# Feature attention, a quantised MX feed-forward layer and an FP4 feed-forward layer

A Trainium2 kernel in raw Bass, and a series of changes to it. Each change is traced through the code, then its result is given.

The kernel runs an attention layer, a feed-forward layer with MX-quantised weights and one with FP4 weights, handing activations on through the DRAM tensors `x1` and `x2`. In each block every engine used there gets its own stream, and `run_pipeline` runs the stage functions over the items with a lag per stage, so different items are in flight at once. Buffers are halved or ringed by `slot`, and the PSUM banks `pG` and `pU` of the FP4 layer alternate by the parity of `use`. Order between and within engines comes from counting semaphores: `then_inc` on the producing instruction, `wait_item` or `wait_slot` in front of the consumer. Most matmuls go through `split_matmul`, which works on float32r high and low parts and adds three of the four products.

## The inputs

The reference program's inputs, by name, type and shape:

~~~text
x: float32 [16, 256, 512]
ctx_2048: float32 [16, 256, 512]
g_xattn: float32 [2]
g_ffn: float32 [2]
L0_ffn_gate_w: float32 [2048, 512]
L0_ffn_up_w: float32 [2048, 512]
L0_ffn_down_w: float32 [512, 2048]
L1_xattn_decay: float32 []
L1_xattn_W_in: float32 [512, 512]
L1_xattn_b_in: float32 [512]
L1_xattn_W_out: float32 [512, 512]
L1_xattn_b_out: float32 [512]
L1_xattn_gamma: float32 [512]
L1_xattn_beta: float32 [512]
L1_ffn_gate_up_packed: int32 [2816, 64]
L1_ffn_gate_up_scales: float16 [4, 2816]
L1_ffn_down_packed: int32 [512, 176]
L1_ffn_down_scales: float16 [11, 512]
~~~

## The kernel

This version passes the check below. Parts that the changes do not touch are left out, as marked.

~~~python
from contextlib import ExitStack
import concourse.bass as bass
from concourse import mybir
from concourse.alu_op_type import AluOpType as ALU
F32 = mybir.dt.float32
F32R = mybir.dt.float32r
F16 = mybir.dt.float16
I32 = mybir.dt.int32
ACT = mybir.ActivationFunctionType
AX = mybir.AxisListType
P = 128
LN_EPS = 1e-5
RMS_EPS = 1e-6
BLOCK = 32
FP8_MAX = 448.0
SCALE_MIN = 1e-30
EXPONENT = 0x7F800000
HALF_BIT = 0x00400000
HIHI_HILO_LOHI = ((0, 0), (0, 1), (1, 0))
def run_pipeline(loop, n_items, unroll, peel, stages):
    most = max(lag for lag, _ in stages)
    start = most + peel
# ... lines 23 to 34 left out
                tick(t, base)
    for t in range(start + rounds * unroll, n_items + most):
        tick(t, None)
def wait_item(eng, sem, n, back=0, per=1, of=None):
    if isinstance(n, int) and n < back:
        return
    eng.wait_ge(sem, (n - back) * per + (per if of is None else of + 1))
def wait_slot(eng, sem, n, slot, slots, dmas=1):
    eng.wait_ge(sem, (n - slot % slots) * (16 * dmas // slots) + 16 * dmas)
def own_wait(eng, passed):
    eng.sem_inc(passed, 1)
class Memory:
    def __init__(self, nc, ctx):
        self.nc, self.ctx = nc, ctx
    def sbuf(self, name, shape, dtype=F32):
        return self.ctx.enter_context(self.nc.sbuf_tensor(name, shape, dtype))
    def psum(self, name, shape=(P, 512)):
        return self.ctx.enter_context(self.nc.psum_tensor(name, list(shape), F32))
    def sem(self, name):
        return self.ctx.enter_context(self.nc.semaphore(name))
    def sems(self, name, n):
        return [self.sem(f"{name}{i}") for i in range(n)]
def split_matmul(pe, out, stationary, moving, first, last):
    for n, (a, b) in enumerate(HIHI_HILO_LOHI):
        mm = pe.matmul(out, stationary[a], moving[b], start=first and n == 0, stop=last and n == 2)
    return mm
def attend(nc, io, shared):
    B, S, D = io["x"].shape
    ST, DB = S // P, D // P
    U = 4
    SCALE = float(D) ** -0.5
    with ExitStack() as ctx:
        m = Memory(nc, ctx)
        X = m.sbuf("x_tiles", [P, U, ST, D])
        C = m.sbuf("ctx_tiles", [P, 2, ST, D])
        CT = m.sbuf("ctx_transposed", [P, 2, DB, S])
        Q = m.sbuf("q", [P, 2, ST, D])
# ... lines 72 to 74 left out
        E = m.sbuf("exps", [P, 2, D])
# ... lines 76 to 106 left out
        weights_psum, weights_ready = m.sem("weights_psum"), m.sem("weights_ready")
        stats_ready, mv_ready, veps_ready = m.sem("stats_ready"), m.sem("mv_ready"), m.sem("veps_ready")
        rstd_ready, q_ready = m.sem("rstd_ready"), m.sem("q_ready")
        qhi_ready, qlo_ready = m.sem("qhi_ready"), m.sem("qlo_ready")
        khi_ready, klo_ready = m.sem("khi_ready"), m.sem("klo_ready")
        scores_ready, nmax_ready, bias_ready = m.sem("scores_ready"), m.sem("nmax_ready"), m.sem("bias_ready")
        exps_ready, ehi_ready, elo_ready = m.sem("exps_ready"), m.sem("ehi_ready"), m.sem("elo_ready")
        rz_ready, vhi_ready, v_ready = m.sem("rz_ready"), m.sem("vhi_ready"), m.sem("v_ready")
        out_ready, out_added = m.sem("out_ready"), m.sem("out_added")
        const_order = m.sem("const_order")
# ... lines 117 to 124 left out
        CONSTS = 7
        @block.sync
        def _(sp):
            def load_x(n, slot):
                sp.dma_start(X[:, slot], x_in[n]).then_inc(x_loaded[slot], 16)
            def load_ctx(n, slot):
                sp.dma_start(C[:, slot % 2], c_in[n]).then_inc(c_loaded[slot % 2], 16)
                sp.dma_start(CT[:, slot % 2], ct_in[n]).then_inc(c_loaded[slot % 2], 16)
            def const(dst, src):
                sp.dma_start(dst, src).then_inc(consts_loaded, 16)
            def next_ctx(n, slot):
                wait_item(sp, scores_ready, n, per=DB)
                own_wait(sp, shared["passed_sp"])
                wait_item(sp, v_ready, n)
                own_wait(sp, shared["passed_sp"])
                load_ctx(n + 2, slot)
            def store_x(n, slot):
                wait_item(sp, out_added, n, per=ST)
                sp.dma_start(x_out[n], X[:, slot]).then_inc(x_stored[slot], 16)
            def next_x(n, slot):
                wait_slot(sp, x_stored[slot], n, slot, U)
                load_x(n + U, slot)
            load_x(0, 0)
            load_ctx(0, 0)
# ... lines 149 to 175 left out
        def _(pool):
            pool.memset(ident[:], 0.0).then_inc(const_order, 1)
            pool.memset(shared["minus_half"][:], -0.5).then_inc(const_order, 1)
            pool.memset(ones[:], 1.0).then_inc(const_order, 1)
            pool.wait_ge(const_order, 3)
            pool.affine_select(out=ident[:], in_=ident[:], compare_op=ALU.not_equal, fill=1.0,
                               base=0, pattern=[[-1, P]], channel_multiplier=1).then_inc(const_order, 1)
            def rstd_of(n, slot):
                h = slot % 2
                wait_item(pool, mv_ready, n, per=ST)
                wait_item(pool, q_ready, n, back=2, per=ST)
                own_wait(pool, shared["passed_pool"])
                pool.tensor_scalar(veps[:, h], mv[:, h, :, 1], LN_EPS, None, ALU.add).then_inc(veps_ready, 1)
                wait_item(pool, veps_ready, n)
                pool.tensor_tensor(rstd[:, h], veps[:, h], shared["minus_half"][:, 0:ST],
                                   ALU.pow).then_inc(rstd_ready, 1)
            def k_lo(n, slot):
                h = slot % 2
                wait_item(pool, khi_ready, n)
                pool.tensor_tensor(Kp[1][:, h], C[:, h], Kp[0][:, h].bitcast(F32), ALU.subtract)\
                    .then_inc(klo_ready, 1)
# ... lines 197 to 204 left out
        def _(act):
# ... lines 206 to 208 left out
            def k_hi(n, slot):
                h = slot % 2
                wait_slot(act, c_loaded[h], n, slot, 2, dmas=2)
                wait_item(act, scores_ready, n, back=2, per=DB)
                act.activation(Kp[0][:, h], C[:, h], ACT.Copy).then_inc(khi_ready, 1)
            def q_hi(n, slot):
                h = slot % 2
                wait_item(act, q_ready, n, per=ST)
                wait_item(act, scores_ready, n, back=2, per=DB)
                act.activation(Qp[0][:, h], Q[:, h], ACT.Copy).then_inc(qhi_ready, 1)
            def exps(n, slot):
                h = slot % 2
                wait_item(act, out_ready, n, back=2, per=ST)
                for e in range(DB):
                    wait_item(act, bias_ready, n, per=DB, of=e)
                    if e >= 2:
                        wait_item(act, elo_ready, n, per=DB, of=e - 2)
                    else:
                        wait_item(act, elo_ready, n, back=1, per=DB, of=e + DB - 2)
                    act.activation(E[:, e % 2], pS[e][:], ACT.Exp, bias=bias[:, h, e:e + 1], scale=SCALE,
# ... lines 229 to 233 left out
        def _(dve):
# ... lines 235 to 241 left out
            def norm_stats(n, slot):
                h = slot % 2
                wait_slot(dve, x_loaded[slot], n, slot, U)
                for t in range(ST):
                    dve.bn_stats(stats[:, h, t], X[:, slot, t]).then_inc(stats_ready, 1)
                wait_item(dve, rstd_ready, n, back=2)
                wait_item(dve, q_ready, n, back=2, per=ST)
                for t in range(ST):
                    wait_item(dve, stats_ready, n, per=ST, of=t)
                    own_wait(dve, shared["passed_dve"])
                    dve.bn_aggr(mv[:, h, t], stats[:, h, t]).then_inc(mv_ready, 1)
            def norm(n, slot):
                h = slot % 2
                wait_item(dve, rstd_ready, n)
                wait_item(dve, qlo_ready, n, back=2)
                for t in range(ST):
                    dve.tensor_scalar(Q[:, h, t], X[:, slot, t], mv[:, h, t, 0:1], rstd[:, h, t:t + 1],
                                      ALU.subtract, ALU.mult).then_inc(q_ready, 1)
            def q_lo(n, slot):
# ... lines 261 to 264 left out
            def maxima(n, slot):
                h = slot % 2
                for e in range(DB):
                    wait_item(dve, scores_ready, n, per=DB, of=e)
                    dve.tensor_reduce(nmax[:, h, e:e + 1], pS[e][:], AX.X, ALU.max, negate=True)\
                        .then_inc(nmax_ready, 1)
                    wait_item(dve, nmax_ready, n, per=DB, of=e)
                    dve.tensor_scalar(bias[:, h, e:e + 1], nmax[:, h, e:e + 1], SCALE, None, ALU.mult)\
                        .then_inc(bias_ready, 1)
            def scale_v(n, slot):
                h = slot % 2
                wait_item(dve, out_ready, n, back=2, per=ST)
                for e in range(DB):
                    wait_item(dve, exps_ready, n, per=DB, of=e)
                    wait_item(dve, ehi_ready, n, per=DB, of=e)
                    dve.reciprocal(rz[:, h, e:e + 1], zsum[:, h, e:e + 1]).then_inc(rz_ready, 1)
                    wait_item(dve, rz_ready, n, per=DB, of=e)
                    dve.tensor_scalar(Vp[0][:, h, e], CT[:, h, e], rz[:, h, e:e + 1], None, ALU.mult)\
                        .then_inc(vhi_ready, 1)
                    wait_item(dve, vhi_ready, n, per=DB, of=e)
                    last = dve.scalar_tensor_tensor(out=Vp[1][:, h, e], in0=CT[:, h, e], scalar=rz[:, h, e:e + 1],
                                                    in1=Vp[0][:, h, e].bitcast(F32), op0=ALU.mult, op1=ALU.subtract)
                last.then_inc(v_ready, 1)
            def add_out(n, slot):
                for t in range(ST):
# ... lines 290 to 306 left out
        def _(pe):
# ... lines 308 to 314 left out
            def scores(n, slot):
                h = slot % 2
                wait_slot(pe, c_loaded[h], n, slot, 2, dmas=2)
                for e in range(DB):
                    for t in range(ST):
                        pe.matmul(pC[:, e * B + n:e * B + n + 1] if isinstance(n, int) else pC[:, bass.ds(n + e * B, 1)],
                                  C[:, h, t, e * P:(e + 1) * P], wcol[:, t:t + 1], start=t == 0, stop=t == ST - 1)
                wait_item(pe, klo_ready, n)
                wait_item(pe, qlo_ready, n)
                for e in range(DB):
                    wait_item(pe, exps_ready, n, back=1, per=DB, of=e)
                    for t in range(ST):
                        mm = split_matmul(pe, pS[e][:], [k[:, h, t, e * P:(e + 1) * P] for k in Kp],
                                          [q[:, h, t] for q in Qp], t == 0, t == ST - 1)
                    mm.then_inc(scores_ready, 1)
            def out(n, slot):
                h = slot % 2
                wait_item(pe, v_ready, n)
                for t in range(ST):
                    wait_item(pe, out_added, n, back=1, per=ST, of=t)
# ... lines 335 to 348 left out
            for e in range(DB):
                pe.matmul(pO[0][0:B, :], states[:, e], WoutT[:, e], start=e == 0, stop=False)
            pe.matmul(pO[0][0:B, :], ones[0:1, 0:B], bout[:], start=False, stop=True).then_inc(summary_psum, 1)
def mx_front(dve, order, first, src, V, M, scale, rinv, ready):
    blocks = src.rearrange("p (k i) -> p k i", i=BLOCK)
# ... lines 354 to 368 left out
MX_STEPS = 6
def mx_weights(nc, io, shared, W):
    (Gp, Dp) = W
    F, D = io["down_w"].shape[1], io["down_w"].shape[0]
    NG = 2 * F // P
    DT = D // P
    ND = DT * F // 512
    U, KB = 4, 512 // P
    with ExitStack() as ctx:
        m = Memory(nc, ctx)
        L = m.sbuf("w_tiles", [P, U, 512])
        V = m.sbuf("w_quantised", [P, 2, 512])
        M = m.sbuf("w_rounders", [P, 2, 512])
# ... lines 382 to 400 left out
        def _(sp):
            for first, count, _ in passes:
                def load(n, slot, first=first):
                    wait_item(sp, w_front, n + first, back=U)
                    sp.dma_start(L[:, slot], source(first, n, slot)).then_inc(w_loaded[slot], 16)
                run_pipeline(sp.Fori, count, U, U, [(0, load)])
        @block.vector
        def _(dve):
            for first, count, place in passes:
                def quantise(n, slot, first=first):
                    i, h = n + first, slot % 2
                    wait_slot(dve, w_loaded[slot], i, slot, U)
                    wait_item(dve, w_turned, i, back=2)
                    wait_item(dve, w_deq, i, back=2)
                    mx_front(dve, w_order, i * MX_STEPS, L[:, slot], V[:, h], M[:, h], scale[:, h], rinv[:], w_front)
                def lo(n, slot, first=first, place=place):
                    wait_item(dve, w_hi, n + first)
                    dve.tensor_tensor(place(1, n, slot), pT[slot][:].rearrange("p (k i) -> p k i", i=P),
                                      place(0, n, slot).bitcast(F32), ALU.subtract).then_inc(w_lo, 1)
                run_pipeline(dve.Fori, count, U, 2, [(0, quantise), (2, lo)])
        @block.gpsimd
        def _(pool):
            for first, count, _ in passes:
                def dequantise(n, slot, first=first):
                    i, h = n + first, slot % 2
                    wait_item(pool, w_front, i)
                    pool.tensor_tensor(V[:, h], V[:, h], M[:, h], ALU.subtract).then_inc(w_sub, 1)
                    wait_item(pool, w_sub, i)
                    Vb = V[:, h].rearrange("p (k i) -> p k i", i=BLOCK)
                    pool.tensor_tensor(Vb, Vb, scale[:, h].unsqueeze(2).to_broadcast([P, 512 // BLOCK, BLOCK]),
                                       ALU.mult).then_inc(w_deq, 1)
                run_pipeline(pool.Fori, count, U, 0, [(0, dequantise)])
        @block.tensor
        def _(pe):
            for first, count, _ in passes:
                def turn(n, slot, first=first):
                    i, h = n + first, slot % 2
                    wait_item(pe, w_deq, i)
                    wait_item(pe, w_lo, i, back=U)
                    for k in range(KB):
                        mm = pe.transpose(pT[slot][:, k * P:(k + 1) * P], V[:, h, k * P:(k + 1) * P], shared["ident"][:])
                    mm.then_inc(w_turned, 1)
                run_pipeline(pe.Fori, count, U, U, [(0, turn)])
        @block.scalar
        def _(act):
            for first, count, place in passes:
                def hi(n, slot, first=first, place=place):
                    wait_item(act, w_turned, n + first)
                    act.activation(place(0, n, slot), pT[slot][:].rearrange("p (k i) -> p k i", i=P),
                                   ACT.Copy).then_inc(w_hi, 1)
                run_pipeline(act.Fori, count, U, 0, [(0, hi)])
def mx_ffn(nc, io, shared, W):
    Gp, Dp = W
    F, D = io["down_w"].shape[1], io["down_w"].shape[0]
    T = shared["x1"].shape[0]
    NT, DB, NC, KB = T // P, D // P, F // 512, 512 // P
    U = 4
    with ExitStack() as ctx:
        m = Memory(nc, ctx)
        X = m.sbuf("x_tiles2", [P, U, D])
        XV = m.sbuf("x_quantised", [P, D])
        V = m.sbuf("h_quantised", [P, 2, 512])
        M = m.sbuf("rounders", [P, 512])
        XT = [m.sbuf(f"xT_{s}", [P, 2, DB, P], F32R) for s in ("hi", "lo")]
        HT = [m.sbuf(f"hT_{s}", [P, KB, P], F32R) for s in ("hi", "lo")]
# ... lines 466 to 487 left out
        def _(sp):
            def load(n, slot):
                sp.dma_start(X[:, slot], shared["x1"][bass.ds(n * P, P), :]).then_inc(x_loaded[slot], 16)
            def store(n, slot):
                wait_item(sp, y_added, n)
                sp.dma_start(shared["x2"][bass.ds(n * P, P), :], X[:, slot]).then_inc(x_stored[slot], 16)
            for n in range(U):
                load(n, n)
            with sp.Fori(0, NT - 2 * U + 1, U) as base:
                for j in range(U):
                    store(base + j, j)
                    wait_slot(sp, x_stored[j], base + j, j, U)
                    load(base + (j + U), j)
            for j in range(U):
                store(NT - U + j, j)
            for j in range(U):
                wait_slot(sp, x_stored[j], NT - U + j, j, U)
        @block.tensor
        def _(pe):
            def turn_x(n, slot):
                wait_item(pe, x_deq, n)
                wait_item(pe, x_lo, n, back=1)
                for k in range(DB):
                    mm = pe.transpose(pX[:, k * P:(k + 1) * P], XV[:, k * P:(k + 1) * P], shared["ident"][:])
                mm.then_inc(x_turned, 1)
            def gate_up(n, slot, c):
                if c == 0:
                    wait_item(pe, x_hi, n)
                    wait_item(pe, x_lo, n)
                if c < 2:
                    wait_item(pe, h_ready, n, back=1, per=NC, of=c + 2)
                else:
                    wait_item(pe, h_ready, n, per=NC, of=c - 2)
                for out, first in ((pG[c % 2], 0), (pU[c % 2], F)):
                    for k in range(DB):
                        mm = split_matmul(pe, out[:], [x[:, slot % 2, k] for x in XT],
                                          [w[:, k, first + c * 512:first + (c + 1) * 512] for w in Gp],
                                          k == 0, k == DB - 1)
                mm.then_inc(gu_ready, 1)
            def turn_h(n, slot, c):
                wait_item(pe, h_deq, n, per=NC, of=c)
                if c:
                    wait_item(pe, h_lo, n, per=NC, of=c - 1)
                else:
                    wait_item(pe, h_lo, n, back=1, per=NC)
                for k in range(KB):
                    mm = pe.transpose(pH[:, k * P:(k + 1) * P], V[:, c % 2, k * P:(k + 1) * P], shared["ident"][:])
                mm.then_inc(h_turned, 1)
            def down(n, slot, c):
                wait_item(pe, h_hi, n, per=NC, of=c)
                wait_item(pe, h_lo, n, per=NC, of=c)
                if c == 0:
                    wait_item(pe, y_added, n, back=2)
                for k in range(KB):
                    mm = split_matmul(pe, pY[slot % 2][:], [h[:, k] for h in HT], [w[:, c * KB + k] for w in Dp],
                                      c == 0 and k == 0, c == NC - 1 and k == KB - 1)
                mm.then_inc(down_done, 1)
            stages = []
            for c in range(NC):
                stages.append(per_chunk(2, turn_h, c + 1) if c + 1 < NC else per_chunk(1, turn_h, 0))
                stages.append(per_chunk(2, down, c))
                if c == NC - 1:
# ... lines 550 to 553 left out
        def _(act):
            def silu(n, slot, c):
                wait_item(act, gu_ready, n, per=NC, of=c)
                if c < 2:
                    wait_item(act, h_turned, n, back=1, per=NC, of=c + 2)
                else:
                    wait_item(act, h_turned, n, per=NC, of=c - 2)
                act.activation(V[:, c % 2], pG[c % 2][:], ACT.Silu).then_inc(silu_ready, 1)
            def h_part(n, slot, c):
                wait_item(act, h_turned, n, per=NC, of=c)
                if c:
                    wait_item(act, down_done, n, per=NC, of=c - 1)
                else:
                    wait_item(act, down_done, n, back=1, per=NC)
                act.activation(HT[0][:], pH[:].rearrange("p (k i) -> p k i", i=P), ACT.Copy).then_inc(h_hi, 1)
            def x_part(n, slot):
                wait_item(act, x_turned, n)
                wait_item(act, gu_ready, n, back=2, per=NC)
                act.activation(XT[0][:, slot % 2], pX[:].rearrange("p (k i) -> p k i", i=P), ACT.Copy).then_inc(x_hi, 1)
            stages = []
            for c in range(NC):
                stages.append(per_chunk(1, silu, c - 1) if c else per_chunk(2, silu, NC - 1))
                stages.append(per_chunk(2, h_part, c + 1) if c + 1 < NC else per_chunk(1, h_part, 0))
            stages.append((0, x_part))
            run_pipeline(act.Fori, NT, U, 2, stages)
        @block.vector
        def _(dve):
            def norm_stats(n, slot):
                wait_slot(dve, x_loaded[slot], n, slot, U)
                dve.bn_stats(stats[:], X[:, slot]).then_inc(stats_ready, 1)
                wait_item(dve, stats_ready, n)
                wait_item(dve, normed, n, back=1)
                own_wait(dve, shared["passed_dve"])
                dve.bn_aggr(mv[:], stats[:]).then_inc(mv_ready, 1)
            def norm_quantise(n, slot):
                wait_item(dve, rstd_ready, n)
                wait_item(dve, x_turned, n, back=1)
                dve.tensor_scalar(XV[:], X[:, slot], mv[:, 0:1], rstd[:, 0:1], ALU.subtract, ALU.mult).then_inc(normed, 1)
                wait_item(dve, normed, n)
                wait_item(dve, h_sub, n, back=1, per=NC, of=1)
                mx_front(dve, x_order, n * MX_STEPS, XV[:], XV[:], M[:], xscale[:], rinv[:], x_front)
            def hidden(n, slot, c):
                wait_item(dve, silu_ready, n, per=NC, of=c)
                V_ = V[:, c % 2]
                dve.tensor_tensor(V_, V_, pU[c % 2][:], ALU.mult).then_inc(h_ready, 1)
                wait_item(dve, h_ready, n, per=NC, of=c)
                if c:
                    wait_item(dve, h_sub, n, per=NC, of=c - 1)
                else:
                    wait_item(dve, h_sub, n, back=1, per=NC)
                if c == 2:
                    wait_item(dve, x_sub, n + 1 if not isinstance(n, int) else min(n + 1, NT - 1))
                mx_front(dve, h_order, (n * NC + c) * MX_STEPS, V_, V_, M[:], hscale[:, c % 2], rinv[:], h_front)
            def h_part(n, slot, c):
                wait_item(dve, h_hi, n, per=NC, of=c)
                dve.tensor_tensor(HT[1][:], pH[:].rearrange("p (k i) -> p k i", i=P), HT[0][:].bitcast(F32),
                                  ALU.subtract).then_inc(h_lo, 1)
            def x_part(n, slot):
                wait_item(dve, x_hi, n)
                dve.tensor_tensor(XT[1][:, slot % 2], pX[:].rearrange("p (k i) -> p k i", i=P),
                                  XT[0][:, slot % 2].bitcast(F32), ALU.subtract).then_inc(x_lo, 1)
            def add_y(n, slot):
                wait_item(dve, down_done, n, per=NC)
# ... lines 617 to 619 left out
            for c in range(NC):
                stages.append(per_chunk(1, hidden, c - 1) if c else per_chunk(2, hidden, NC - 1))
                stages.append(per_chunk(2, h_part, c + 1) if c + 1 < NC else per_chunk(1, h_part, 0))
                if c == 0:
                    stages.append((0, norm_stats))
                if c == 2:
                    stages.append((0, norm_quantise))
            stages.append((2, add_y))
            stages.append((0, x_part))
            run_pipeline(dve.Fori, NT, U, 2, stages)
        @block.gpsimd
        def _(pool):
            def rstd_of(n, slot):
                wait_item(pool, mv_ready, n)
                own_wait(pool, shared["passed_pool"])
                pool.tensor_scalar(veps[:], mv[:, 1:2], LN_EPS, None, ALU.add).then_inc(veps_ready, 1)
                wait_item(pool, veps_ready, n)
                pool.tensor_tensor(rstd[:], veps[:], shared["minus_half"][:, 0:1], ALU.pow).then_inc(rstd_ready, 1)
            def back(front, sub, deq, i, V_, scale):
                Vb = V_.rearrange("p (k i) -> p k i", i=BLOCK)
                pool.wait_ge(front, i + 1)
                pool.tensor_tensor(V_, V_, M[:], ALU.subtract).then_inc(sub, 1)
                pool.wait_ge(sub, i + 1)
                pool.tensor_tensor(Vb, Vb, scale.unsqueeze(2).to_broadcast([P, 512 // BLOCK, BLOCK]),
# ... lines 644 to 649 left out
            for c in range(NC):
                stages.append(per_chunk(1, h_back, c - 1) if c else per_chunk(2, h_back, NC - 1))
                if c == 0:
                    stages.append((0, rstd_of))
# ... lines 654 to 656 left out
def mx_layer(nc, io, shared):
    F, D = io["down_w"].shape[1], io["down_w"].shape[0]
    with ExitStack() as ctx:
        m = Memory(nc, ctx)
        W = ([m.sbuf(f"gate_upT_{s}", [P, D // P, 2 * F], F32R) for s in ("hi", "lo")],
# ... lines 662 to 664 left out
def fp4_weights(nc, io, shared, Wp):
    total = Wp[0].shape[1]
    CH = 1408
    N = total // CH
# ... lines 669 to 690 left out
        def _(sp):
            sp.dma_start(shift[:], io["nibble_shifts"]).then_inc(shifts_loaded, 16)
            def load(n, slot):
                wait_item(sp, sign_ready, n, back=2)
                wait_item(sp, scaled, n, back=2)
                sp.dma_start(words[:, slot], io["fp4_packed"][:, span(n)]).then_inc(words_loaded[slot], 16)
                sp.dma_start(scales[:, slot], io["fp4_scales"][0:1, span(n)].to_broadcast([P, CH]))\
                    .then_inc(words_loaded[slot], 16)
            run_pipeline(sp.Fori, N, 2, 2, [(0, load)])
        @block.vector
        def _(dve):
            dve.memset(less_8[:], -8.0).then_inc(less_8_ready, 1)
            dve.wait_ge(shifts_loaded, 16)
            def codes(n, slot):
                wait_slot(dve, words_loaded[slot], n, slot, 2, dmas=2)
                wait_item(dve, act_parts, n, back=2, per=2)
                wait_item(dve, mid_ready, n, back=2)
                dve.tensor_scalar(code[:, slot], words[:, slot], shift[:, 0:1], 7, ALU.logical_shift_right,
                                  ALU.bitwise_and).then_inc(code_ready, 1)
                wait_item(dve, signed, n, back=2)
                dve.tensor_scalar(sign[:, slot], words[:, slot], shift[:, 1:2], -2147483648, ALU.logical_shift_left,
                                  ALU.bitwise_and).then_inc(sign_ready, 1)
            def values(n, slot):
                wait_item(dve, act_parts, n, per=2)
                wait_item(dve, wlo_ready, n, back=2)
                dve.scalar_tensor_tensor(out=half[:, slot], in0=code[:, slot], scalar=2.0, in1=half[:, slot],
                                         op0=ALU.subtract, op1=ALU.max).then_inc(mid_ready, 1)
                wait_item(dve, mid_ready, n)
                dve.tensor_tensor(half[:, slot], half[:, slot], twice[:, slot], ALU.max).then_inc(mag_ready, 1)
                wait_item(dve, mag_ready, n)
                dve.tensor_tensor(val[:, slot], half[:, slot], scales[:, slot], ALU.mult).then_inc(scaled, 1)
                wait_item(dve, scaled, n)
                dve.tensor_tensor(val[:, slot].bitcast(I32), val[:, slot].bitcast(I32), sign[:, slot],
                                  ALU.bitwise_xor).then_inc(signed, 1)
            run_pipeline(dve.Fori, N, 2, 2, [(0, codes), (1, values)])
        @block.scalar
        def _(act):
            act.wait_ge(less_8_ready, 1)
            def parts(n, slot):
                wait_item(act, code_ready, n)
                wait_item(act, scaled, n, back=2)
                act.activation(half[:, slot], code[:, slot], ACT.Copy, scale=0.5).then_inc(act_parts, 1)
                act.activation(twice[:, slot], code[:, slot], ACT.Identity, bias=less_8[:, 0:1], scale=2.0)\
                    .then_inc(act_parts, 1)
            def hi(n, slot):
                wait_item(act, signed, n)
                act.activation(Wp[0][:, span(n)], val[:, slot], ACT.Copy).then_inc(whi_ready, 1)
            run_pipeline(act.Fori, N, 2, 2, [(0, parts), (1, hi)])
        @block.gpsimd
        def _(pool):
            def lo(n, slot):
                wait_item(pool, whi_ready, n)
                pool.tensor_tensor(Wp[1][:, span(n)], val[:, slot], Wp[0][:, span(n)].bitcast(F32), ALU.subtract)\
                    .then_inc(wlo_ready, 1)
            run_pipeline(pool.Fori, N, 2, 0, [(0, lo)])
def fp4_ffn(nc, io, shared, Wp, out):
    B = shared["summary"].shape[0]
    T, D = shared["x2"].shape
    F = io["fp4_inner"]
    DB, FB = D // P, F // P
    GT = 512 // P
    NG = T // (GT * P)
    GB = B // NG
    U = 2
    USES = FB + 2
    down_at = DB * 2 * F
    with ExitStack() as ctx:
        m = Memory(nc, ctx)
        X = m.sbuf("x_groups", [P, U, GT, D])
        Z = m.sbuf("z_group", [P, GT, D])
        summ = m.sbuf("summary_bc", [P, U, GB, D])
        gamma, beta = m.sbuf("gamma_bc", [P, D]), m.sbuf("beta_bc", [P, D])
        XT = [m.sbuf(f"x3T_{s}", [P, U, DB, GT * P], F32R) for s in ("hi", "lo")]
        H = m.sbuf("h3", [P, 2, GT * P])
        HT = [m.sbuf(f"h3_{s}", [P, 2, GT * P], F32R) for s in ("hi", "lo")]
# ... lines 766 to 778 left out
        gu_ready, silu_ready, h_ready = m.sem("gu3_ready"), m.sem("silu3_ready"), m.sem("h3_ready")
        h_hi, h_lo, down_done = m.sem("h3_hi"), m.sem("h3_lo"), m.sem("down3_done")
        squared, meps_ready, rrms_ready, grms_ready = (m.sem(n) for n in ("squared", "meps_r", "rrms_r", "grms_r"))
        y_added = m.sem("y3_added")
# ... lines 783 to 786 left out
        def gate_w(part, g, b, up):
            at = g * 2 * F + up * F + b * P
            return Wp[part][:, at:at + P]
        def down_w(part, b):
            return Wp[part][:, down_at + b * D:down_at + (b + 1) * D]
        @block.sync
        def _(sp):
            def load(n, slot):
                sp.dma_start(X[:, slot], x_in[n]).then_inc(x_loaded[slot], 16)
                for b in range(GB):
                    sp.dma_start(summ[:, slot, b], shared["summary"][bass.ds(n * GB + b, 1), :].to_broadcast([P, D]))\
                        .then_inc(s_loaded[slot], 16)
            def store(n, slot):
                wait_item(sp, y_added, n, per=GT)
                sp.dma_start(x_out[n], X[:, slot]).then_inc(stored[slot], 16)
            sp.dma_start(gamma[:], io["gamma"].rearrange("(a n) -> a n", a=1).to_broadcast([P, D])).then_inc(consts_loaded, 16)
            sp.dma_start(beta[:], io["beta"].rearrange("(a n) -> a n", a=1).to_broadcast([P, D])).then_inc(consts_loaded, 16)
            load(0, 0)
            load(1, 1)
            with sp.Fori(0, NG - 2 * U + 1, U) as base:
                for j in range(U):
                    store(base + j, j)
                    wait_slot(sp, stored[j], base + j, j, U)
                    load(base + (j + U), j)
            for j in range(U):
                store(NG - U + j, j)
            for j in range(U):
                wait_slot(sp, stored[j], NG - U + j, j, U)
        @block.vector
        def _(dve):
            dve.wait_ge(consts_loaded, 32)
            dve.tensor_scalar(gamma[:], gamma[:], gates[:, 1:2], None, ALU.mult).then_inc(affine_ready, 1)
            dve.tensor_scalar(beta[:], beta[:], gates[:, 1:2], None, ALU.mult).then_inc(affine_ready, 1)
            dve.wait_ge(affine_ready, 2)
            def statistics(src, n, k):
                wait_item(dve, normed, n, per=3, of=k - 1) if k else wait_item(dve, normed, n, back=1, per=3)
                for t in range(GT):
                    ins = dve.bn_stats(stats[:, t], src[:, t])
                ins.then_inc(stats_ready, 1)
                wait_item(dve, stats_ready, n, per=3, of=k)
                own_wait(dve, shared["passed_dve"])
                for t in range(GT):
                    ins = dve.bn_aggr(mv[:, t], stats[:, t])
                ins.then_inc(mv_ready, 1)
            def normalise(dst, src, n, k):
                wait_item(dve, rstd_ready, n, per=3, of=k)
                for t in range(GT):
                    ins = dve.tensor_scalar(dst[:, t], src[:, t], mv[:, t, 0:1], rstd[:, t:t + 1], ALU.subtract, ALU.mult)
                ins.then_inc(normed, 1)
            def mix_1(n, slot):
# ... lines 837 to 850 left out
                dve.tensor_tensor(X[:, slot], X[:, slot], Z[:], ALU.add).then_inc(mixed, 1)
                wait_item(dve, mixed, n)
                statistics(X[:, slot], n, 2)
            def mix_6(n, slot):
                normalise(Z[:].rearrange("p t (g j w) -> p t g w j", g=DB, j=8),
                          X[:, slot].rearrange("p t (g w j) -> p t g w j", g=DB, j=8), n, 2)
            def x_part(n, slot):
                for t in range(GT):
                    wait_item(dve, x_hi, n, per=GT, of=t)
                    use = (slot - 1) % U * USES + FB + t // 2
                    bank = (pG, pU)[t % 2][use % 2]
                    dve.tensor_tensor(XT[1][:, slot, :, t * P:(t + 1) * P], bank[:].rearrange("p (k i) -> p k i", i=P),
                                      XT[0][:, slot, :, t * P:(t + 1) * P].bitcast(F32), ALU.subtract).then_inc(x_lo, 1)
            def hidden(n, slot, b):
                use = slot * USES + b
                h = b % 2
                wait_item(dve, silu_ready, n, per=FB, of=b)
                dve.tensor_tensor(H[:, h], H[:, h], pU[use % 2][:], ALU.mult).then_inc(h_ready, 1)
                wait_item(dve, h_hi, n, per=FB, of=b)
                dve.tensor_tensor(HT[1][:, h], H[:, h], HT[0][:, h].bitcast(F32), ALU.subtract).then_inc(h_lo, 1)
            def add_y(n, slot):
                wait_item(dve, rrms_ready, n)
# ... lines 873 to 878 left out
            stages = []
            for b in range(FB):
                stages.append((1, lambda n, slot, b=b: hidden(n, slot, b)))
                if b in between:
# ... lines 883 to 885 left out
        def _(pool):
            pool.wait_ge(affine_ready, 2)
            def rstd_of(n, slot, k):
                wait_item(pool, mv_ready, n, per=3, of=k)
                own_wait(pool, shared["passed_pool"])
                pool.tensor_scalar(veps[:], mv[:, :, 1], LN_EPS, None, ALU.add).then_inc(veps_ready, 1)
                wait_item(pool, veps_ready, n, per=3, of=k)
# ... lines 893 to 906 left out
            def rms(n, slot):
                wait_item(pool, squared, n, per=GT)
                own_wait(pool, shared["passed_pool"])
                pool.tensor_scalar(meps[:], sums[:], 1.0 / D, RMS_EPS, ALU.mult, ALU.add).then_inc(meps_ready, 1)
                wait_item(pool, meps_ready, n)
                pool.tensor_tensor(rrms[:], meps[:], minus_half[:], ALU.pow).then_inc(rrms_ready, 1)
            run_pipeline(pool.Fori, NG, U, 2, [(0, mix), (1, rms)])
        @block.scalar
        def _(act):
            def silu(n, slot, b):
                use = slot * USES + b
                h = b % 2
                wait_item(act, gu_ready, n, per=FB, of=b)
                if b >= 2:
                    wait_item(act, h_lo, n, per=FB, of=b - 2)
                else:
                    wait_item(act, h_lo, n, back=1, per=FB)
                act.activation(H[:, h], pG[use % 2][:], ACT.Silu).then_inc(silu_ready, 1)
                wait_item(act, h_ready, n, per=FB, of=b)
                if b >= 2:
                    wait_item(act, down_done, n, per=FB, of=b - 2)
                else:
                    wait_item(act, down_done, n, back=1, per=FB)
                act.activation(HT[0][:, h], H[:, h], ACT.Copy).then_inc(h_hi, 1)
            def x_part(n, slot):
                for t in range(GT):
                    use = (slot - 1) % U * USES + FB + t // 2
                    bank = (pG, pU)[t % 2][use % 2]
                    wait_item(act, x_turned, n, per=GT, of=t)
                    act.activation(XT[0][:, slot, :, t * P:(t + 1) * P], bank[:].rearrange("p (k i) -> p k i", i=P),
                                   ACT.Copy).then_inc(x_hi, 1)
            def squares_of(n, slot):
                wait_item(act, down_done, n, per=FB)
                wait_item(act, meps_ready, n, back=1)
                for t in range(GT):
                    if t >= 2:
                        wait_item(act, squared, n, per=GT, of=t - 2)
                    act.activation(squares[:, t % 2], pY[t][:], ACT.Square, accum_out=sums[:, t:t + 1]).then_inc(squared, 1)
            stages = [(1, lambda n, slot, b=b: silu(n, slot, b)) for b in range(FB)]
            run_pipeline(act.Fori, NG, U, 2, stages + [(0, x_part), (1, squares_of)])
        @block.tensor
        def _(pe):
            def gate_up(n, slot, b):
                use = slot * USES + b
                if b == 0:
                    wait_item(pe, x_hi, n, per=GT)
                    wait_item(pe, x_lo, n, per=GT)
                if b >= 2:
                    wait_item(pe, h_ready, n, per=FB, of=b - 2)
                for bank, up in ((pG[use % 2], 0), (pU[use % 2], 1)):
                    for g in range(DB):
                        mm = split_matmul(pe, bank[:], [gate_w(s, g, b, up) for s in (0, 1)],
                                          [x[:, slot, g] for x in XT], g == 0, g == DB - 1)
                mm.then_inc(gu_ready, 1)
            def down(n, slot, b):
                wait_item(pe, h_hi, n, per=FB, of=b)
                wait_item(pe, h_lo, n, per=FB, of=b)
                for t in range(GT):
                    if b == 0:
                        wait_item(pe, y_added, n, back=1, per=GT, of=t)
                    mm = split_matmul(pe, pY[t][:], [h[:, b % 2, t * P:(t + 1) * P] for h in HT],
                                      [down_w(s, b) for s in (0, 1)], b == 0, b == FB - 1)
                mm.then_inc(down_done, 1)
            def turn(n, slot):
                wait_item(pe, normed, n, per=3)
                for t in range(GT):
                    use = (slot - 1) % U * USES + FB + t // 2
                    bank = (pG, pU)[t % 2][use % 2]
                    if t % 2 == 0:
                        wait_item(pe, h_ready, n, back=1, per=FB, of=FB - 2 + t // 2)
                    for g in range(DB):
                        mm = pe.transpose(bank[:, g * P:(g + 1) * P], Z[:, t, g * P:(g + 1) * P], shared["ident"][:])
                    mm.then_inc(x_turned, 1)
            stages = []
            for b in range(FB):
                stages.append((1, lambda n, slot, b=b: gate_up(n, slot, b)))
                if b:
                    stages.append((1, lambda n, slot, b=b: down(n, slot, b - 1)))
            stages.append((0, turn))
            stages.append((1, lambda n, slot: down(n, slot, FB - 1)))
            run_pipeline(pe.Fori, NG, U, 2, stages)
def fp4_layer(nc, io, shared, out):
    D, F = shared["x2"].shape[1], io["fp4_inner"]
# ... lines 990 to 994 left out
def build(nc, io, out, debug=None):
    B, S, D = io["x"].shape
    T = B * S
    with ExitStack() as ctx:
        m = Memory(nc, ctx)
        shared = {
# ... lines 1001 to 1003 left out
            "x1": nc.dram_tensor("x_after_attention", [T, D], F32, kind="Internal").ap(),
            "x2": nc.dram_tensor("x_after_mx_ffn", [T, D], F32, kind="Internal").ap(),
            "summary": nc.dram_tensor("summary", [B, D], F32, kind="Internal").ap(),
# ... lines 1007 to 1010 left out
def kernel(**inputs):
# ... lines 1012 to 1015 left out
    D = a["x"].shape[-1]
# ... lines 1017 to 1025 left out
    arrays = {
# ... lines 1027 to 1032 left out
        "fp4_packed": np.tile(words, (8, 1)), "fp4_scales": scales,
# ... lines 1034 to 1037 left out
    io = {name[3:]: nc.dram_tensor(name, value.shape, mybir.dt.from_np(value.dtype), kind="ExternalInput").ap()
          for name, value in arrays.items()}
    io["fp4_inner"] = F4
    out = nc.dram_tensor("out", a["x"].shape, F32, kind="ExternalOutput").ap()
# ... lines 1042 to 1044 left out
~~~

## The check

Each version is built for the chip and then run in the instruction-level simulator with its race detector on. The run must end, and the outputs must be finite and agree with the reference within bounds. A version can fail by a data race (a PSUM bank conflict among them), a semaphore race, a deadlock, NaN or inf, wrong values, a read of memory that it has not written, or a refusal by the build. The simulator fills memory that was never written with NaN and refuses most reads of bytes that still belong to an earlier tile.

## Change 1, to the kernel above

~~~diff
--- before.py
+++ after.py
@@ -276,6 +276,8 @@
                 wait_item(dve, out_ready, n, back=2, per=ST)
                 for e in range(DB):
                     wait_item(dve, exps_ready, n, per=DB, of=e)
+                    if e == 0:
+                        pass
                     wait_item(dve, ehi_ready, n, per=DB, of=e)
                     dve.reciprocal(rz[:, h, e:e + 1], zsum[:, h, e:e + 1]).then_inc(rz_ready, 1)
                     wait_item(dve, rz_ready, n, per=DB, of=e)
@@ -857,7 +859,7 @@
             def x_part(n, slot):
                 for t in range(GT):
                     wait_item(dve, x_hi, n, per=GT, of=t)
-                    use = (slot - 1) % U * USES + FB + t // 2
+                    use = slot * USES + FB + t // 2
                     bank = (pG, pU)[t % 2][use % 2]
                     dve.tensor_tensor(XT[1][:, slot, :, t * P:(t + 1) * P], bank[:].rearrange("p (k i) -> p k i", i=P),
                                       XT[0][:, slot, :, t * P:(t + 1) * P].bitcast(F32), ALU.subtract).then_inc(x_lo, 1)
@@ -920,7 +922,7 @@
                 if b >= 2:
                     wait_item(act, h_lo, n, per=FB, of=b - 2)
                 else:
-                    wait_item(act, h_lo, n, back=1, per=FB)
+                    wait_item(act, h_lo, n, back=1, per=FB, of=FB - 1 if (FB - 1) % 2 == h else FB - 1)
                 act.activation(H[:, h], pG[use % 2][:], ACT.Silu).then_inc(silu_ready, 1)
                 wait_item(act, h_ready, n, per=FB, of=b)
                 if b >= 2:
@@ -930,7 +932,7 @@
                 act.activation(HT[0][:, h], H[:, h], ACT.Copy).then_inc(h_hi, 1)
             def x_part(n, slot):
                 for t in range(GT):
-                    use = (slot - 1) % U * USES + FB + t // 2
+                    use = slot * USES + FB + t // 2
                     bank = (pG, pU)[t % 2][use % 2]
                     wait_item(act, x_turned, n, per=GT, of=t)
                     act.activation(XT[0][:, slot, :, t * P:(t + 1) * P], bank[:].rearrange("p (k i) -> p k i", i=P),
@@ -946,13 +948,23 @@
             run_pipeline(act.Fori, NG, U, 2, stages + [(0, x_part), (1, squares_of)])
         @block.tensor
         def _(pe):
+            def free(n, slot, k):
+                last, back = (k - 2, 0) if k >= 2 else (k - 2 + USES, 1)
+                if last < FB:
+                    wait_item(pe, h_ready, n, back=back, per=FB, of=last)
+                else:
+                    wait_item(pe, x_lo, n if back == 0 else n + 1, back=0, per=GT, of=2 * (last - FB) + 1) if False else \
+                        pe_wait_x(n, back, 2 * (last - FB) + 1)
+            def pe_wait_x(n, back, t):
+                if isinstance(n, int) and n - back < -1:
+                    return
+                pe.wait_ge(x_lo, (n - back + 1) * GT + t + 1)
             def gate_up(n, slot, b):
                 use = slot * USES + b
                 if b == 0:
                     wait_item(pe, x_hi, n, per=GT)
                     wait_item(pe, x_lo, n, per=GT)
-                if b >= 2:
-                    wait_item(pe, h_ready, n, per=FB, of=b - 2)
+                free(n, slot, b)
                 for bank, up in ((pG[use % 2], 0), (pU[use % 2], 1)):
                     for g in range(DB):
                         mm = split_matmul(pe, bank[:], [gate_w(s, g, b, up) for s in (0, 1)],
@@ -970,7 +982,7 @@
             def turn(n, slot):
                 wait_item(pe, normed, n, per=3)
                 for t in range(GT):
-                    use = (slot - 1) % U * USES + FB + t // 2
+                    use = slot * USES + FB + t // 2
                     bank = (pG, pU)[t % 2][use % 2]
                     if t % 2 == 0:
                         wait_item(pe, h_ready, n, back=1, per=FB, of=FB - 2 + t // 2)
~~~

The change numbers the banks of `turn` and both `x_part` functions from the item's own `slot` and has `gate_up` call a new `free`, besides rewrites in `silu` and `scale_v`. Two things are to be checked: whether each bank `turn` overwrites has had its last reader covered by the wait on `h_ready`, and whether every `x_lo` count that `free` waits for can be reached at that point.

Each `Wp` part spans `DB * 2 * F + FB * D` = 1536*FB columns (D = 512, one bank), filled in chunks of `CH = 1408` = 128 * 11. Two such fp32 parts exceed 224 KiB per partition at FB = 22, so FB = 11 and `USES` = 13. For item 0, `gate_up` at b = 9 fills `pG[1]` (use 9), and at b = 10 it fills `pG[0]` (use 10), which the Silu of b = 10 reads.

The stage list puts `turn` at lag 0 behind `gate_up` at lag 1, so `turn` of item 1 follows on PE. In slot 1 at t = 0 its use is 13 + 11 = 24, bank `pG[0]`. Its wait, `of=FB - 2 + t // 2`, asks `h_ready` for 10, which `hidden` of b = 9 supplies.

In `free`, b = 0 and 1 ask `x_lo` for n*GT + 2 and n*GT + 4. The wait at `if b == 0:` already asked for n*GT + 4, so both are reachable.

`turn` therefore writes `pG[0]` with the Silu of b = 10 unordered against it. The Trainium skill's PSUM page calls two engines on one bank and quadrant at once a collision.

Verdict: it fails with a data race.

Result: the version failed with a data race.

~~~text
PsumBankConflict: PSUM bank conflict (core 0): Activation READ(p3G0) and the earlier PE WRITE(p3G0) both use PSUM bank 0, partitions 0-31, and nothing orders them: the earlier instruction is PE instruction #6765 and engine Activation is only synchronized with PE instructions through #6749. Two engines may not access one 2048-byte PSUM bank within the same 32-partition quadrant at the same time, reads included and whether or not their bytes overlap (here partitions 0-127 on PE and 0-127 on Activation): the bank is one single-ported RAM per partition and the hardware does not arbitrate. On trn2 the NEFF runs to completion and NRT reports TRAINIUM_NC_ERROR_TYPE_PSUM_COLLISION (NRT_EXEC_COMPLETED_WITH_ERR, code 1004), a colliding read can return corrupted data and a colliding Activation or DVE write is mostly dropped; measured for every pairing of a PE write, an Activation read or write and a DVE read or write in one block, clean across quadrants and across banks. Order the two with a semaphore wait, or put them on different banks. (neuron-cc's scheduler fences such pairs, in a pass concourse does not run; Tile serializes the accesses to each PSUM bank.)
[cut]
~~~

## Change 2, to the kernel above

~~~diff
--- before.py
+++ after.py
@@ -276,6 +276,8 @@
                 wait_item(dve, out_ready, n, back=2, per=ST)
                 for e in range(DB):
                     wait_item(dve, exps_ready, n, per=DB, of=e)
+                    if e == 0:
+                        pass
                     wait_item(dve, ehi_ready, n, per=DB, of=e)
                     dve.reciprocal(rz[:, h, e:e + 1], zsum[:, h, e:e + 1]).then_inc(rz_ready, 1)
                     wait_item(dve, rz_ready, n, per=DB, of=e)
@@ -920,7 +922,7 @@
                 if b >= 2:
                     wait_item(act, h_lo, n, per=FB, of=b - 2)
                 else:
-                    wait_item(act, h_lo, n, back=1, per=FB)
+                    wait_item(act, h_lo, n, back=1, per=FB, of=FB - 1 if (FB - 1) % 2 == h else FB - 1)
                 act.activation(H[:, h], pG[use % 2][:], ACT.Silu).then_inc(silu_ready, 1)
                 wait_item(act, h_ready, n, per=FB, of=b)
                 if b >= 2:
@@ -930,7 +932,7 @@
                 act.activation(HT[0][:, h], H[:, h], ACT.Copy).then_inc(h_hi, 1)
             def x_part(n, slot):
                 for t in range(GT):
-                    use = (slot - 1) % U * USES + FB + t // 2
+                    use = slot * USES + FB + t // 2
                     bank = (pG, pU)[t % 2][use % 2]
                     wait_item(act, x_turned, n, per=GT, of=t)
                     act.activation(XT[0][:, slot, :, t * P:(t + 1) * P], bank[:].rearrange("p (k i) -> p k i", i=P),
@@ -946,6 +948,17 @@
             run_pipeline(act.Fori, NG, U, 2, stages + [(0, x_part), (1, squares_of)])
         @block.tensor
         def _(pe):
+            def free(n, slot, k):
+                last, back = (k - 2, 0) if k >= 2 else (k - 2 + USES, 1)
+                if last < FB:
+                    wait_item(pe, h_ready, n, back=back, per=FB, of=last)
+                else:
+                    wait_item(pe, x_lo, n if back == 0 else n + 1, back=0, per=GT, of=2 * (last - FB) + 1) if False else \
+                        pe_wait_x(n, back, 2 * (last - FB) + 1)
+            def pe_wait_x(n, back, t):
+                if isinstance(n, int) and n - back < -1:
+                    return
+                pe.wait_ge(x_lo, (n - back + 1) * GT + t + 1)
             def gate_up(n, slot, b):
                 use = slot * USES + b
                 if b == 0:
~~~

The change numbers the banks in the `x_part` of `act` from `slot * USES`, defines `free` and `pe_wait_x` without calling them, and spells out the `of` of one `h_lo` wait. Two things are to be checked: whether the bank that `x_part` copies into `XT[0]` is the one `turn` wrote for that `t`, and whether the `h_lo` wait in `silu` still asks for the same count.

Each `Wp` part spans `DB * 2 * F + FB * D` = 1536*FB columns (D = 512, one bank), filled in chunks of `CH = 1408` = 128 * 11. Two such fp32 parts exceed 224 KiB per partition at FB = 22, so FB = 11 and `USES` = 13. For item 0 in slot 0, `turn` computes `(slot - 1) % U * USES + FB + t // 2` = 24 at t = 0 and writes `pG[0]`. It reaches `pG[1]` at t = 2, with use 25. The changed `x_part` of `act` computes 0 + 11 at t = 0 and reads `pG[1]`.

That read waits for `x_turned` at 1, which t = 0 supplies with the eight transposes of t = 1 and t = 2 behind it in PE's stream, so nothing orders the read after them. `gate_up` has lag 1, so no matmul of item 0 has used the bank. The layer before used `pX`, `pH` and two each of `pG`, `pU` and `pY`, all eight banks, so the bytes still belong to an earlier tile.

The `h_lo` wait has FB - 1 in both arms: (n - 1)*FB + FB, the unchanged count. The read of `pG[1]` is the one refused.

Verdict: it reads memory that it has not written, or goes out of bounds.

Result: the version read memory that it had not written, or went out of bounds.

~~~text
RuntimeError: Attempt to read data for psum tensor p3G1 (id: 22) accessed memory that's potentially conflicting with
  - pGate1 (line 52, 
~~~

## Change 3, to the kernel above

~~~diff
--- before.py
+++ after.py
@@ -41,8 +41,8 @@
     eng.wait_ge(sem, (n - back) * per + (per if of is None else of + 1))
 def wait_slot(eng, sem, n, slot, slots, dmas=1):
     eng.wait_ge(sem, (n - slot % slots) * (16 * dmas // slots) + 16 * dmas)
-def own_wait(eng, passed):
-    eng.sem_inc(passed, 1)
+def own_wait(eng, sem):
+    eng.wait_ge(sem, 1)
 class Memory:
     def __init__(self, nc, ctx):
         self.nc, self.ctx = nc, ctx
@@ -134,9 +134,9 @@
                 sp.dma_start(dst, src).then_inc(consts_loaded, 16)
             def next_ctx(n, slot):
                 wait_item(sp, scores_ready, n, per=DB)
-                own_wait(sp, shared["passed_sp"])
+                own_wait(sp, scores_ready)
                 wait_item(sp, v_ready, n)
-                own_wait(sp, shared["passed_sp"])
+                own_wait(sp, v_ready)
                 load_ctx(n + 2, slot)
             def store_x(n, slot):
                 wait_item(sp, out_added, n, per=ST)
@@ -276,6 +276,8 @@
                 wait_item(dve, out_ready, n, back=2, per=ST)
                 for e in range(DB):
                     wait_item(dve, exps_ready, n, per=DB, of=e)
+                    if e == 0:
+                        pass
                     wait_item(dve, ehi_ready, n, per=DB, of=e)
                     dve.reciprocal(rz[:, h, e:e + 1], zsum[:, h, e:e + 1]).then_inc(rz_ready, 1)
                     wait_item(dve, rz_ready, n, per=DB, of=e)
@@ -920,7 +922,7 @@
                 if b >= 2:
                     wait_item(act, h_lo, n, per=FB, of=b - 2)
                 else:
-                    wait_item(act, h_lo, n, back=1, per=FB)
+                    wait_item(act, h_lo, n, back=1, per=FB, of=FB - 1 if (FB - 1) % 2 == h else FB - 1)
                 act.activation(H[:, h], pG[use % 2][:], ACT.Silu).then_inc(silu_ready, 1)
                 wait_item(act, h_ready, n, per=FB, of=b)
                 if b >= 2:
~~~

The change turns `own_wait` from an increment into a wait for 1 and passes it `scores_ready` and `v_ready` in `next_ctx`, leaving its other callers as they were. Two things are to be checked: whether `passed_pool` and `passed_dve` reach 1 for the callers that still pass them, and whether the added waits in `next_ctx` are met whenever the `wait_item` before each is.

In the kernel, `eng.sem_inc(passed, 1)` was the line through which calls such as `own_wait(dve, shared["passed_dve"])` raised their semaphore. The diff replaces it by `eng.wait_ge(sem, 1)`, so the same calls now wait for 1 on a semaphore that they used to raise. On item 0, `norm_stats` in `attend` issues its `bn_stats`, passes the `stats_ready` wait for t = 0 and stops at `own_wait` with `passed_dve` at 0.

The first `bn_aggr` stands behind that wait, so `mv_ready` stays 0. `rstd_of` on Pool needs `mv_ready` at ST and never raises `rstd_ready`. `norm` needs `rstd_ready` at 1, so `q_ready` stays 0, and `q_hi` on ACT stays parked at its count of ST. `passed_pool` has the same fault, but Pool is held at `mv_ready` in front of it, so the DVE stop comes first.

In `next_ctx` the preceding waits ask for n*DB + DB of `scores_ready` and n + 1 of `v_ready`. Each is at least 1, so the added waits hold nothing more. Nothing printed raises `passed_dve` any more, so DVE does not leave its stop and the engines behind it wait without end.

Verdict: it deadlocks.

Result: the version deadlocked.

~~~text
DeadlockException: Deadlock detected!
simulate(): machine quiescent with 15 timeline(s) still parked — deadlock:
  The program has branches, so an instruction said to be still to come may never run.
  Core 0: DVE is stuck at I-774 (BNStatsAggregate, kernel.py:252): passed_dve (Sem101) is 0 and must be >= 1. Nothing found on this core adds to it.
  Core 0: ACT is stuck at I-451 (Activation, kernel.py:218): q_ready (Sem124) is 0 and must be >= 2. DVE I-779 (TensorScalarPtr, kernel.py:258) would add 1, but comes 3 instructions after I-774, where DVE is stuck; 15 more instructions would add to it.
  Core 0: PE is stuck at I-1425 (EventSemaphore, just before kernel.py:59): klo_ready (Sem128) is 
~~~

## Change 4, to the kernel above

~~~diff
--- before.py
+++ after.py
@@ -276,6 +276,8 @@
                 wait_item(dve, out_ready, n, back=2, per=ST)
                 for e in range(DB):
                     wait_item(dve, exps_ready, n, per=DB, of=e)
+                    if e == 0:
+                        pass
                     wait_item(dve, ehi_ready, n, per=DB, of=e)
                     dve.reciprocal(rz[:, h, e:e + 1], zsum[:, h, e:e + 1]).then_inc(rz_ready, 1)
                     wait_item(dve, rz_ready, n, per=DB, of=e)
@@ -631,7 +633,7 @@
         def _(pool):
             def rstd_of(n, slot):
                 wait_item(pool, mv_ready, n)
-                own_wait(pool, shared["passed_pool"])
+                own_wait(pool, mv_ready)
                 pool.tensor_scalar(veps[:], mv[:, 1:2], LN_EPS, None, ALU.add).then_inc(veps_ready, 1)
                 wait_item(pool, veps_ready, n)
                 pool.tensor_tensor(rstd[:], veps[:], shared["minus_half"][:, 0:1], ALU.pow).then_inc(rstd_ready, 1)
@@ -824,7 +826,7 @@
                     ins = dve.bn_stats(stats[:, t], src[:, t])
                 ins.then_inc(stats_ready, 1)
                 wait_item(dve, stats_ready, n, per=3, of=k)
-                own_wait(dve, shared["passed_dve"])
+                own_wait(dve, stats_ready)
                 for t in range(GT):
                     ins = dve.bn_aggr(mv[:, t], stats[:, t])
                 ins.then_inc(mv_ready, 1)
@@ -920,7 +922,7 @@
                 if b >= 2:
                     wait_item(act, h_lo, n, per=FB, of=b - 2)
                 else:
-                    wait_item(act, h_lo, n, back=1, per=FB)
+                    wait_item(act, h_lo, n, back=1, per=FB, of=FB - 1 if (FB - 1) % 2 == h else FB - 1)
                 act.activation(H[:, h], pG[use % 2][:], ACT.Silu).then_inc(silu_ready, 1)
                 wait_item(act, h_ready, n, per=FB, of=b)
                 if b >= 2:
~~~

The change passes `mv_ready` to `own_wait` in the `rstd_of` of `mx_ffn` and `stats_ready` in the `statistics` of `fp4_ffn`, where a `passed_` semaphore stood. Two things are to be checked: whether the count of `mv_ready` at each wait in `rstd_of` proves that item's `bn_aggr` finished, and whether the count of `stats_ready` at each wait in `statistics` proves that the matching `bn_stats` finished.

`own_wait` executes `eng.sem_inc(passed, 1)`, so `own_wait(pool, mv_ready)` adds 1 to the semaphore that `bn_aggr` also raises by 1. Item 0's `bn_aggr` brings `mv_ready` to 1, `rstd_of` passes its wait, and Pool itself makes it 2. For item 1, `wait_item(pool, mv_ready, n)` asks for 2 and passes at once. Pool then reads `mv[:, 1:2]` with item 1's `bn_aggr` still to come.

On DVE that `bn_aggr` waits for `stats_ready` at 2 and `normed` at 1. `normed` at 1 follows `rstd_ready` at 1, which covers Pool's read for item 0 only. The write of `mv` is therefore unordered against Pool's read for item 1: a race.

In `statistics`, group k = 0 of item 0 brings `stats_ready` to 1 and `own_wait` makes it 2, which is what k = 1 asks for. Its `bn_aggr` can then read `stats` before its own `bn_stats` ends; the Trainium skill's VectorE page says such a same-engine read needs a semaphore. `mx_ffn` stores `shared["x2"]`, the tensor `fp4_ffn` starts from, so the race on `mv` is met first.

Verdict: it fails with a data race.

Result: the version failed with a data race.

~~~text
RaceCondition: Single-core race (core 0)
WRITE(mean_var2) without proper synchronization with prior op READ(mean_var2) which is Pool instruction #222, but this WRITE is only synchronized with Pool instructions through #221.
Prior Instruction I-6325 :  PL TensorScalarPtr out=[dt.float32@var_eps2_set:[[1, 128], [1, 1]]] in=[dt.float32@mean_var2_set+1:[[2, 128], [1, 1]], 0.00001] op0=AluOpType.add reverse0=False op1=AluOpType.bypass reverse1=False apply_transpose=False is_tensor_scalar_addr=False is_scalar_tensor_tensor=False is_tensor_tensor_scan=False negate_second_output=False  update:S[veps_ready2]++1
Current Instruction I-5155 : DVE BNStatsAggregate out=[dt.float32@mean_var2_set:[[2, 128], [1, 2]]] in=[dt.float32@ln_stats2_set:[[6, 128], [1, 6]]]  update:S[mv_ready2]++1
~~~

## Change 5, to the kernel above

~~~diff
--- before.py
+++ after.py
@@ -184,7 +184,6 @@
                 h = slot % 2
                 wait_item(pool, mv_ready, n, per=ST)
                 wait_item(pool, q_ready, n, back=2, per=ST)
-                own_wait(pool, shared["passed_pool"])
                 pool.tensor_scalar(veps[:, h], mv[:, h, :, 1], LN_EPS, None, ALU.add).then_inc(veps_ready, 1)
                 wait_item(pool, veps_ready, n)
                 pool.tensor_tensor(rstd[:, h], veps[:, h], shared["minus_half"][:, 0:ST],
@@ -248,7 +247,6 @@
                 wait_item(dve, q_ready, n, back=2, per=ST)
                 for t in range(ST):
                     wait_item(dve, stats_ready, n, per=ST, of=t)
-                    own_wait(dve, shared["passed_dve"])
                     dve.bn_aggr(mv[:, h, t], stats[:, h, t]).then_inc(mv_ready, 1)
             def norm(n, slot):
                 h = slot % 2
@@ -276,6 +274,8 @@
                 wait_item(dve, out_ready, n, back=2, per=ST)
                 for e in range(DB):
                     wait_item(dve, exps_ready, n, per=DB, of=e)
+                    if e == 0:
+                        pass
                     wait_item(dve, ehi_ready, n, per=DB, of=e)
                     dve.reciprocal(rz[:, h, e:e + 1], zsum[:, h, e:e + 1]).then_inc(rz_ready, 1)
                     wait_item(dve, rz_ready, n, per=DB, of=e)
@@ -583,7 +583,6 @@
                 dve.bn_stats(stats[:], X[:, slot]).then_inc(stats_ready, 1)
                 wait_item(dve, stats_ready, n)
                 wait_item(dve, normed, n, back=1)
-                own_wait(dve, shared["passed_dve"])
                 dve.bn_aggr(mv[:], stats[:]).then_inc(mv_ready, 1)
             def norm_quantise(n, slot):
                 wait_item(dve, rstd_ready, n)
@@ -920,7 +919,7 @@
                 if b >= 2:
                     wait_item(act, h_lo, n, per=FB, of=b - 2)
                 else:
-                    wait_item(act, h_lo, n, back=1, per=FB)
+                    wait_item(act, h_lo, n, back=1, per=FB, of=FB - 1 if (FB - 1) % 2 == h else FB - 1)
                 act.activation(H[:, h], pG[use % 2][:], ACT.Silu).then_inc(silu_ready, 1)
                 wait_item(act, h_ready, n, per=FB, of=b)
                 if b >= 2:
~~~

The change removes the `own_wait` calls from `rstd_of` and `norm_stats` in `attend` and from `norm_stats` in `mx_ffn`, besides rewrites in `scale_v` and `silu`. Two things are to be checked: whether each `bn_aggr` stays ordered after the `bn_stats` it reads and the earlier readers of `mv`, and whether no wait depends on the removed increments of `passed_dve` and `passed_pool`.

In `attend`, `wait_item(dve, stats_ready, n, per=ST, of=t)` still stands before each `bn_aggr` and asks for n*ST + t + 1. Every `bn_stats` adds 1 on completion and VectorE is strict FIFO, so that count includes item n's `bn_stats` of t. Half `h` of `mv` was last used by item n - 2. `rstd_ready` at n - 1 covers Pool's `veps` read of it, and `q_ready` at (n - 1)*ST covers all ST reads in `norm`.

In `mx_ffn`, `stats_ready` at n + 1 covers the `bn_stats`. `normed` at n covers item n - 1's read of `mv[:, 0:1]`; that instruction waited for `rstd_ready`, raised behind Pool's read of `mv[:, 1:2]`.

The removed call ran `eng.sem_inc(passed, 1)`, which raises a count and holds nothing back. The waits in these functions name `x_loaded`, `mv_ready`, `q_ready`, `veps_ready`, `stats_ready`, `rstd_ready` and `normed`, each raised by `then_inc` on its producer. None counts a `passed_` increment, and no other printed wait does. In `silu` both arms give FB - 1, so the count stays n*FB.

Verdict: it passes the check.

Result: the version passed the check.
